# A change to a kernel

A Trainium2 kernel in Tile. Each change is traced through the code before it is run; then its result is given, and at the end why.

## The inputs

From the reference program:

~~~python
kernel_name = 'mk_xattn_ffn_d1_seqx_r2_228e2e'
~~~

The reference program's inputs, by name, type and shape:

~~~text
x: float32 [8, 1024, 1024]
ctx_2048: float32 [8, 64, 1024]
mask_BxS2_bk0: bool [8, 64]
L0_ffn_weight: float32 [1024, 1024]
L0_ffn_lora_A: float32 [8, 16, 1024]
L0_ffn_lora_B: float32 [8, 1024, 16]
L0_ffn_router_w: float32 [8, 1024]
~~~

## The kernel

This version passes the check below. Parts that the changes do not touch are left out, as marked.

~~~python
import math
from contextlib import ExitStack
import concourse.bass as bass
import concourse.tile as tile
from concourse import mybir
from concourse.bass import ts
from concourse.masks import make_identity
from concourse._compat import with_exitstack
F32 = mybir.dt.float32
U32 = mybir.dt.uint32
U8 = mybir.dt.uint8
AF = mybir.ActivationFunctionType
ALU = mybir.AluOpType
AX = mybir.AxisListType
P = 128
# ... lines 16 to 18 left out
@with_exitstack
def kernel_body(
    ctx: ExitStack,
    tc: tile.TileContext,
    x: bass.AP,
    mem: bass.AP,
    mask: bass.AP,
    w_t: bass.AP,
    ar_t: bass.AP,
    lb: bass.AP,
    out: bass.AP,
):
    nc = tc.nc
    B, S, D = x.shape
    M = mem.shape[1]
    O = w_t.shape[1]
    ER = lb.shape[0]
    E = ar_t.shape[1] - ER
    R = ER // E
    KD = D // P
    HB = 512
    NH = O // HB
    NT = B * S // P
    TPB = S // P
    QD = D // 4
    NB = 32
    xf = x.rearrange("b s d -> (b s) d")
    of = out.rearrange("b s d -> (b s) d")
    memf = mem.rearrange("b m d -> (b m) d")
    NP = NT // 2
    NQ = NP // 2
    PPB = TPB // 2
    KH = KD // 2
    HK = KH // 2
    HH = HB // 2
    const = ctx.enter_context(tc.tile_pool(name="const", bufs=1))
    xpool = ctx.enter_context(tc.tile_pool(name="xpool", bufs=5))
    ring = ctx.enter_context(tc.tile_pool(name="ring", bufs=6))
# ... lines 57 to 63 stand in the diff
    ps_pp = ctx.enter_context(tc.tile_pool(name="ps_pp", bufs=6, space=bass.MemoryType.PSUM))
    mm, tt = nc.tensor.matmul, nc.vector.tensor_tensor
    def bank_of(name: str):
        return ps_pp.tile([P, HB], F32, tag="pp", name=name)
    def load_blocked(dst, rows):
        v = rows.rearrange("(t i) d -> i t d", i=NB)
        for q in range(4):
            nc.sync.dma_start(
                out=dst[q * NB : (q + 1) * NB], in_=v[:, :, q * QD : (q + 1) * QD]
            )
    def transpose_blocked(dst, src):
        nc.vector.transpose(
            dst.rearrange("p k (t i) -> p t k i", i=NB),
            src.rearrange("p t (k i) -> p t k i", i=NB),
        )
    xts, xss, mems = {}, {}, {}
    def load_xs(u: int):
        xss[u] = []
        for r in range(2):
            xs = ring.tile([P, 4, QD], F32, tag="ring", name=f"xs_{u}_{r}")
            load_blocked(xs, xf[(2 * u + r) * P : (2 * u + r + 1) * P, :])
            xss[u].append(xs)
    def load_xt(u: int):
        xts[u] = xpool.tile([P, 2, D], F32, tag="xt", name=f"xt_{u}")
        v = xf[2 * u * P : (2 * u + 2) * P, :].rearrange("(j p) d -> p j d", p=P)
        for r in (0, 1) if u < 2 else (slice(0, 2),):
            nc.sync.dma_start(out=xts[u][:, r, :], in_=v[:, r, :])
    def load_mem(b: int, halves=(0, 1)):
        if b not in mems:
            mems[b] = memp.tile([2 * M, D], F32, tag="mem", name=f"mem_{b}")
        for h in halves:
            nc.sync.dma_start(out=mems[b][h * M : (h + 1) * M, :], in_=mem[b])
    art_sb = const.tile([P, KD, ER + E], F32, name="art_sb")
    art_v = ar_t.rearrange("(q k i) c -> q i k c", q=4, i=NB)
    wt_v = w_t.rearrange("(q k i) o -> q i k o", q=4, i=NB)
    blk = {}
    def load_w(kh: int, oh: int):
        w = const.tile([P, KH, HB], F32, name=f"w{kh + 1}{oh + 1}")
        for q in range(4):
            nc.sync.dma_start(
                out=w[q * NB : (q + 1) * NB, :, :],
                in_=wt_v[q][:, kh * KH : (kh + 1) * KH, ts(oh, HB)],
            )
        blk[kh + 1, oh + 1] = w
    load_xt(0)
    load_mem(0, (0,))
    mask_u8 = const.tile([P, B, M], U8, name="mask_u8")
    nc.sync.dma_start(
        out=mask_u8.rearrange("p b m -> p (b m)"),
        in_=mask.rearrange("b m -> (b m)").partition_broadcast(P),
    )
    load_mem(0, (1,))
    for q in range(4):
        nc.sync.dma_start(out=art_sb[q * NB : (q + 1) * NB, :, :], in_=art_v[q])
    load_xt(1)
    load_w(0, 0)
    load_w(1, 1)
    load_w(0, 1)
    lb_sb = const.tile([ER, O], F32, name="lb_sb")
    nc.sync.dma_start(out=lb_sb, in_=lb)
    load_w(1, 0)
    load_xs(2)
    load_xt(2)
    ident = const.tile([P, P], F32, name="ident")
    make_identity(nc, ident)
    eps_sb = const.tile([P, 2], F32, name="eps_sb")
    nc.gpsimd.memset(eps_sb[:, 0:1], EPS)
    nc.gpsimd.memset(eps_sb[:, 1:2], EPS * D)
    iota_e = const.tile([P, 2, E], F32, name="iota_e")
    for e in range(E):
        nc.gpsimd.memset(iota_e[:, :, e : e + 1], float(e))
    biases, valids = {}, {}
    def mask_bias(b: int):
        biases[b] = memp.tile([P, M], F32, tag="bias", name=f"bias_{b}")
        nc.vector.tensor_copy(biases[b], mask_u8[:, b, :])
        valids[b] = memp.tile([P, 1], F32, tag="valid", name=f"valid_{b}")
        nc.vector.tensor_reduce(valids[b], biases[b], AX.X, ALU.max)
        nc.vector.tensor_scalar(biases[b], biases[b], NEG, -NEG, ALU.mult, ALU.add)
    def keep_warm(count: int, src):
        idle = bank_of("idle")
        n = src.shape[-1]
        for _ in range(count):
            mm(idle[:, :n], ident, src, start=True, stop=True)
    def row_stats(mv, src, name: str, parts: int = P):
        st = small.tile([P, D // HB, 6], F32, tag="st", name=f"st_{name}")
        for c in range(D // HB):
# ... lines 150 to 174 stand in the diff
        stds[u] = small.tile([P, 2, 1], F32, tag="std_att", name=f"std_att{u}")
        nc.scalar.activation(
# ... lines 177 to 189 stand in the diff
        nc.vector.tensor_scalar(
            mc[:M].rearrange("p (k q i) -> p k q i", q=4, i=NB) if chunks else mc[:M],
            blocked(m[:M]) if chunks else m[:M],
            mcs[b, "mv"][:M, 0:1],
            None,
            ALU.subtract,
        )
        return mc
    def void_mem(b: int):
# ... lines 199 to 205 stand in the diff
        nc.scalar.copy(mt, tr)
        mem_ts[b, chunks] = mt
    def send_mem(b: int):
        mc = centre_mem(b, False)
        mcs[b] = dram.tile([M, D], F32, tag="md", name=f"md_{b}", bufs=2)
        nc.sync.dma_start(out=mcs[b], in_=mc[:M])
        void_mem(b)
        msr = ring.tile([P, D], F32, tag="ring", name=f"ms_{b}")
        ms = msr[:, : M // NB * QD].rearrange("p (t c) -> p t c", c=QD)
# ... lines 215 to 221 stand in the diff
    def transpose_pe(parts, src, name: str):
        for c in range(2):
            v = bank_of(f"tr_{name}_{c}").rearrange("p (k i) -> p k i", i=P)
            for k in range(KH):
                nc.tensor.transpose(v[:, k, :], src[:, ts(c * KH + k, P)], ident)
            nc.scalar.copy(parts[c], v)
    def xT_tile(u: int, r: int):
        t = ring.tile([P, KD, P], F32, tag="ring", name=f"xT_{u}_{r}")
        x_ts.setdefault(u, []).append(t)
        return t
    def att_turn_pe(u: int, r: int):
        t = xT_tile(u, r)
        transpose_pe((t[:, :KH, :], t[:, KH:, :]), xts[u][:, r, :], f"x{u}_{r}")
    def att_turn(u: int):
        for r in range(2):
            transpose_blocked(xT_tile(u, r), xss[u][r])
    def att_scores(u: int):
        mt = mem_ts[u // PPB, u > 1]
        sct = ps_at.tile([2 * M, P], F32, tag="at", name=f"sct_{u}")
        for k in range(KD):
            for r in range(2):
                mm(
# ... lines 244 to 250 stand in the diff
        nc.vector.reciprocal(sts[u], stds.pop(u))
    def att_sc(u: int):
        sc = ps_at.tile([P, 2, M], F32, tag="at", name=f"sc_{u}")
        nc.tensor.transpose(sc.rearrange("p j m -> p (j m)"), scs.pop(u), ident)
        scs[u] = sc
    def att_exp(u: int):
        b, rstd, sc = u // PPB, sts.pop(u), scs.pop(u)
        s = small.tile([P, 2, M], F32, tag="s", name=f"s_{u}")
        for r in range(2):
            nc.vector.scalar_tensor_tensor(
                s[:, r, :], sc[:, r, :], rstd[:, r, :], biases[b], ALU.mult, ALU.add
            )
        mx = small.tile([P, 2], F32, tag="mx", name=f"mx_{u}")
        nc.vector.tensor_reduce(mx, s, AX.X, ALU.max, negate=True)
        den = small.tile([P, 2], F32, tag="den", name=f"den_{u}")
        for r in range(2):
            nc.scalar.activation(
                s[:, r, :], s[:, r, :], AF.Exp, bias=mx[:, r : r + 1],
                accum_out=den[:, r : r + 1],
            )
        ps[u] = s, den
    def att_divide(u: int):
        s, den = ps[u]
        rden = small.tile([P, 2], F32, tag="rden", name=f"rden_{u}")
        nc.vector.reciprocal(rden, den)
        tt(s, s, rden.unsqueeze(2).to_broadcast([P, 2, M]), ALU.mult)
        ps[u] = s
# ... lines 278 to 284 stand in the diff
        for c in range(NH):
            for r in range(2):
                ro = bank_of(f"ro_{u}_{c}_{r}")
                rows = slice(r * M, (r + 1) * M)
                mm(ro, pts[u][rows, :], m[rows, ts(c, HB)], start=True, stop=True)
                ros[u, c, r] = ro
    def att_add_tile(u: int, r: int):
        for c in range(NH):
            add(u, ros.pop((u, c, r)), r, c)
    def att_add(u: int):
        for r in range(2):
            att_add_tile(u, r)
    nst = {}
    def norm_stats(u: int, r: int, at_once: bool = True):
        mv = small.tile([P, 2], F32, tag=f"mv_ffn{r}", name=f"mv_ffn{u}_{r}")
        row_stats(mv, xts[u][:, r, :], f"ffn{u}_{r}")
        nst[u, r] = mv
        if at_once:
            norm_std(u, r)
    def norm_std(u: int, r: int):
        mv = nst[u, r]
        std = small.tile([P, 1], F32, tag=f"std_ffn{r}", name=f"std_ffn{u}_{r}")
        nc.scalar.activation(std, mv[:, 1:2], AF.Sqrt, bias=eps_sb[:, 0:1])
        nst[u, r] = mv, std
    def norm_rows(u: int, r: int, here: bool):
        mv, std = nst.pop((u, r))
        rstd = small.tile([P, 1], F32, tag=f"rstd_ffn{r}", name=f"rstd_ffn{u}_{r}")
        nc.vector.reciprocal(rstd, std)
        h = ring.tile([P, D], F32, tag="ring", name=f"h_{u}_{r}")
        hss.setdefault(u, []).append(h)
        if here:
            nc.vector.tensor_scalar(
                h.rearrange("p (k q i) -> p k q i", q=4, i=NB), blocked(xts[u][:, r, :]),
                mv[:, 0:1], rstd, ALU.subtract, ALU.mult,
            )
            return
        nmr = small.tile([P, 1], F32, tag=f"nmr{r}", name=f"nmr{u}_{r}")
        nc.vector.scalar_tensor_tensor(nmr, mv[:, 0:1], -1.0, rstd, ALU.mult, ALU.mult)
        nc.scalar.activation(h, xts[u][:, r, :], AF.Identity, bias=nmr, scale=rstd)
    def norm_send(u: int):
        hds[u] = dram.tile([2 * P, D], F32, tag="hd", name=f"hd_{u}")
        hs_in, hss[u] = hss[u], []
        for r in range(2):
            nc.sync.dma_start(out=hds[u][r * P : (r + 1) * P, :], in_=hs_in[r])
        for r in range(2):
# ... lines 330 to 336 stand in the diff
    def rt_turn_pe(u: int, r: int):
        if r == 0:
            h_tiles(u)
        transpose_pe((has[u][:, r], hbs[u][:, r]), hss[u][r], f"h{u}_{r}")
    def rt_turn_tile(u: int, r: int):
        if r == 0:
            h_tiles(u)
        half = KH * NB
        for t, c in ((has[u], 0), (hbs[u], half)):
            transpose_blocked(t[:, r], hss[u][r][:, :, c : c + half])
    def rt_turn(u: int):
# ... lines 348 to 360 stand in the diff
        idx = small.tile([P, 2, 8], U32, tag="idx", name=f"idx_{u}")
        for r in range(2):
            nc.vector.max(top[:, r, :], axl[:, r, ER : ER + E])
        dl = small.tile([P, 2, 1], F32, tag="dl", name=f"dl_{u}")
        tt(dl, top[:, :, 1:2], top[:, :, 0:1], ALU.subtract)
        e2 = small.tile([P, 2, 1], F32, tag="e2", name=f"e2_{u}")
        nc.scalar.activation(e2, dl, AF.Exp)
        for r in range(2):
            nc.vector.max_index(idx[:, r, :], top[:, r, :], axl[:, r, ER : ER + E])
        idf = small.tile([P, 2, 2], F32, tag="idf", name=f"idf_{u}")
        nc.vector.tensor_copy(idf, idx[:, :, 0:2])
        we = small.tile([P, 2, E], F32, tag="we", name=f"we_{u}")
        we2 = small.tile([P, 2, E], F32, tag="we2", name=f"we2_{u}")
        for t, i in ((we, 0), (we2, 1)):
            tt(t, iota_e, idf[:, :, i : i + 1].to_broadcast([P, 2, E]), ALU.is_equal)
        w1 = small.tile([P, 2, 1], F32, tag="w1", name=f"w1_{u}")
        nc.vector.tensor_scalar(w1, e2, 1.0, None, ALU.add)
        nc.vector.reciprocal(w1, w1)
        w2 = small.tile([P, 2, 1], F32, tag="w2", name=f"w2_{u}")
        tt(w2, w1, e2, ALU.mult)
        for t, w in ((we, w1), (we2, w2)):
            tt(t, t, w.to_broadcast([P, 2, E]), ALU.mult)
        tt(we, we, we2, ALU.add)
        for r in range(2):
            ax_e = axl[:, r, :ER].rearrange("p (e r) -> p e r", r=R)
            tt(ax_e, ax_e, we[:, r, :].unsqueeze(2).to_broadcast([P, E, R]), ALU.mult)
    def rt_turn_low_rank(u: int):
        axl = axls.pop(u)
# ... lines 389 to 395 stand in the diff
        def one():
            tt(s1, a21, a22, ALU.add)
            tt(s2, s1, a11, ALU.subtract)
        def two():
            tt(s4, a12, s2, ALU.subtract)
# ... lines 401 to 414 stand in the diff
    def weight_sums(*todo):
        for k in range(KH):
            for o, x1, x2, op in todo:
                tt(o[:, k, :], x1[:, k, :], x2[:, k, :], op)
    quarters = {}
    def quarter(w, i: int, j: int):
        return w[:, i * HK : (i + 1) * HK, j * HH : (j + 1) * HH]
    def quarter_sums(name: str, w):
        b11, b12, b21, b22 = [quarter(w, i, j) for i in (0, 1) for j in (0, 1)]
        q2, q3, q4 = [
            const.tile([P, HK, HH], F32, name=f"{name}_{i}") for i in (2, 3, 4)
        ]
        tt(q3, b22, b12, ALU.subtract)
        tt(q2, q3, b11, ALU.add)
        tt(b12, b12, b11, ALU.subtract)
        tt(q4, b21, q2, ALU.subtract)
        quarters[name] = b11, b21, b22, b12, q2, q3, q4
    def add(u: int, bank, r: int, c: int):
        xc = xts[u][:, r, ts(c, HB)]
        tt(xc, bank, xc, ALU.add)
    def lora(u: int, bank, r: int, c0: int, n: int):
        mm(bank, axwts[u][:, r, :], lb_sb[:, c0 : c0 + n], start=False, stop=True,
# ... lines 437 to 447 stand in the diff
            pps[u] = bank_of(f"b5_{u}"), bank_of(f"ch_{u}")
        b5, chain = pps[u]
# ... lines 450 to 460 stand in the diff
        b5, chain = pps[u]
        if i == 5:
            add(u, b5, 1, 1)
# ... lines 464 to 537 stand in the diff
            out=of[(2 * u + r) * P : (2 * u + r + 1) * P, cols], in_=xts[u][:, r, cols]
        )
    def start():
        keep_warm(8, ident)
        for r in range(2):
            x_stats_vector(0, r)
            att_turn_pe(0, r)
        keep_warm(5, ident)
        turn_mem_pe(0, False)
        mask_bias(0)
        x_std(0)
        void_mem(0)
        keep_warm(2, ident)
        att_rstd(0)
        att_scores(0)
        att_sc(0)
        att_exp(0)
        x_stats_vector(1, 0)
        att_turn_pe(1, 0)
        att_divide(0)
        att_turn_p(0)
        att_readout(0)
        x_stats_vector(1, 1)
        x_std(1)
        att_turn_pe(1, 1)
        att_add_tile(0, 0)
        norm_stats(0, 0)
        att_add_tile(0, 1)
        norm_rows(0, 0, True)
        norm_stats(0, 1)
        att_scores(1)
        keep_warm(2, w11[:, 0, :])
        rt_turn_pe(0, 0)
        norm_rows(0, 1, True)
        att_rstd(1)
        att_sc(1)
        att_exp(1)
        product(0, 1)
        rt_turn_pe(0, 1)
        att_divide(1)
        att_turn_p(1)
        rt_low_rank(0)
        nc.scalar.mul(lb_sb, lb_sb, SCALING)
        product_add(0, 1)
        rt_sums(0)
        att_readout(1)
        weight_sums((t3, w22, w12, ALU.subtract), (t2, t3, w11, ALU.add))
        product(0, 6)
        rt_top(0)
        product_add(0, 6)
        rt_turn_low_rank(0)
        weight_sums((t1, w12, w11, ALU.subtract))
        product(0, 7)
        att_add_tile(1, 0)
        product_add(0, 7)
        norm_stats(1, 0)
        att_add_tile(1, 1)
        norm_rows(1, 0, True)
        norm_stats(1, 1)
        product(0, 5)
        product(0, 8)
        product_add(0, 5)
# ... lines 600 to 602 left out
        product(1, 1)
        product_add(0, 8)
        rt_turn_pe(1, 1)
        x_stats(2)
        att_turn(2)
        product_add(1, 1)
        rt_low_rank(1)
        rt_sums(1)
        att_scores(2)
        load_xs(3)
        load_xt(3)
        load_mem(1)
        product(1, 6, lambda: att_sc(2))
        att_rstd(2)
        att_exp(2)
        att_turn(3)
        rt_top(1)
        product_add(1, 6)
        att_divide(2)
        product(1, 5, lambda: att_turn_p(2), 2)
        rt_turn_low_rank(1)
        weight_sums((t4, w21, t2, ALU.subtract))
        product_add(1, 5)
        product(1, 7)
        product_add(1, 7)
        att_readout(2)
        product(1, 8)
        att_add(2)
        product_add(1, 8)
    def norm(u: int):
        for r in range(2):
            norm_rows(u, r, False)
        norm_send(u)
    def first_joint():
        end = joint_plain(3, 0)
        x_stats(3)
        for r in range(2):
            norm_stats(2, r)
        norm(2)
        end()
        att_scores(3)
        end = joint_plain(3, 1, lambda: att_sc(3))
        att_rstd(3)
        att_exp(3)
        end()
        att_divide(3)
        load_xs(4)
        load_xt(4)
        end = joint_plain(2, 0, lambda: att_turn_p(3), 1)
        mask_bias(1)
        send_mem(1)
        end()
        att_readout(3)
        end = joint_plain(2, 1)
        att_add(3)
        rt_turn(2)
        end()
        for r in range(2):
            norm_stats(3, r)
# ... lines 662 to 787 stand in the diff
                store(p, 1)
        pending.append(last)
    engines = mybir.EngineType
    with tc.manual_schedule(engines={engines.PE, engines.DVE, engines.Activation, engines.SP}):
        start()
        first_joint()
        for q in range(1, NQ):
            quad(2 * q)
        pending.pop()()
_OUT_SHAPE = (8, 1024, 1024)
def kernel(**inputs):
    import numpy as _np
    import concourse.bacc as _bacc
    import concourse.tile as _tile
    from concourse import mybir as _mybir
    from concourse.bass_utils import run_bass_kernel_spmd as _run
    lora_a = _np.asarray(inputs["L0_ffn_lora_A"])
    lora_b = _np.asarray(inputs["L0_ffn_lora_B"])
    n_e, n_r, d_in = lora_a.shape
    router = _np.asarray(inputs["L0_ffn_router_w"])
    laid_out = {
        "x": _np.asarray(inputs["x"]),
        "ctx": _np.asarray(inputs["ctx_2048"]),
        "mask": _np.asarray(inputs["mask_BxS2_bk0"]),
        "w_t": _np.asarray(inputs["L0_ffn_weight"]).T,
        "ar_t": _np.concatenate([lora_a.reshape(n_e * n_r, d_in), router], axis=0).T,
        "lb": lora_b.transpose(0, 2, 1).reshape(n_e * n_r, lora_b.shape[1]),
    }
    nc = _bacc.Bacc("TRN2", target_bir_lowering=False, num_devices=1)
    arrays, args = {}, []
    for name, a in laid_out.items():
        a = _np.ascontiguousarray(a)
        arrays[f"in_{name}_dram"] = a
        args.append(
            nc.dram_tensor(
                f"in_{name}_dram", a.shape, _mybir.dt.from_np(a.dtype), kind="ExternalInput"
            ).ap()
        )
    args.append(
# ... lines 827 to 832 left out
~~~

## The check

Each version is built for the chip and then run in the instruction-level simulator with its race detector on. The run must end, and the outputs must be finite and agree with the reference within bounds. A version can fail by a data race, a semaphore race, a deadlock, NaN or inf, wrong values, a read of memory that it has not written, or a refusal by the build. The simulator fills memory that was never written with NaN and refuses most reads of bytes that still belong to an earlier tile. Tile gives a tile its slot at its first write; tiles of one tag take their slots in the order in which the code first writes them, while other ready work may be reordered; a deadlock over slots is found when the kernel is built. The race detector takes semaphore waits and drains, with what follows from them, as order. Queue order serves between TensorE's matmuls and transposes, except in the row-tile case below; on another engine it does not order a compute instruction's write after an earlier compute instruction's read, whatever the distance. It also counts as data races, when nothing orders them, two engines on one PSUM bank and 32-partition quadrant, reads included; two matmuls from different row tiles of one tiling mode into one bank and quadrant; and two Pool instructions in which different Q7 cores both read or both write the same 16 partitions, the cores being counted from each operand's start partition. A wait on an engine's compute instruction covers its earlier compute instructions. Most reads of SBUF or PSUM bytes last written under another tensor's name are refused, padding included.

## Change 1, to the kernel above

~~~diff
--- before.py
+++ after.py
@@ -57,7 +57,7 @@
     turned = ctx.enter_context(tc.tile_pool(name="turned", bufs=2))
     sums = ctx.enter_context(tc.tile_pool(name="sums", bufs=1))
     memp = ctx.enter_context(tc.tile_pool(name="memp", bufs=2))
-    small = ctx.enter_context(tc.tile_pool(name="small", bufs=2))
+    small = ctx.enter_context(tc.tile_pool(name="small", bufs=1))
     dram = ctx.enter_context(tc.tile_pool(name="dram", bufs=3, space=bass.MemoryType.DRAM))
     ps_at = ctx.enter_context(tc.tile_pool(name="ps_at", bufs=1, space=bass.MemoryType.PSUM))
     ps_rt = ctx.enter_context(tc.tile_pool(name="ps_rt", bufs=1, space=bass.MemoryType.PSUM))
@@ -150,25 +150,35 @@
             nc.vector.bn_stats(st[:parts, c, :], src[:, ts(c, HB)])
         nc.vector.bn_aggr(mv, st[:parts])
     sts, stds = {}, {}
-    def x_stats(u: int):
+    def x_sums(u: int):
         sm = small.tile([P, 2, 1], F32, tag="sm", name=f"sm_{u}")
         nm = small.tile([P, 2, 1], F32, tag="nm", name=f"nm_{u}")
+        for r in range(2):
+            nc.scalar.activation(
+                nowhere, xts[u][:, r, :], AF.Identity, accum_out=sm[:, r, :]
+            )
+        nc.scalar.mul(nm, sm, -1.0 / D)
+        stds[u] = nm
+    def x_squares(u: int):
         ss = small.tile([P, 2, 1], F32, tag="ss", name=f"ss_{u}")
         for r in range(2):
             nc.scalar.activation(
-                junk, xts[u][:, r, :], AF.Identity, accum_out=sm[:, r, :]
-            )
-        nc.scalar.mul(nm, sm, -1.0 / D)
-        for r in range(2):
-            nc.scalar.activation(
-                junk, xts[u][:, r, :], AF.Square, bias=nm[:, r, :], accum_out=ss[:, r, :]
-            )
+                nowhere, xts[u][:, r, :], AF.Square, bias=stds[u][:, r, :],
+                accum_out=ss[:, r, :],
+            )
+        stds[u] = ss
+    def x_root(u: int):
+        ss = stds[u]
         stds[u] = small.tile([P, 2, 1], F32, tag="std_att", name=f"std_att{u}")
         nc.scalar.activation(stds[u], ss, AF.Sqrt, bias=eps_sb[:, 1:2])
+    def x_stats(u: int):
+        x_sums(u)
+        x_squares(u)
+        x_root(u)
     xmv = {}
     def x_stats_vector(u: int, r: int):
         if r == 0:
-            xmv[u] = small.tile([P, 2, 2], F32, tag="mv_att", name=f"mv_att{u}")
+            xmv[u] = small.tile([P, 2, 2], F32, tag="mv_att", name=f"mv_att{u}", bufs=2)
         row_stats(xmv[u][:, r, :], xts[u][:, r, :], f"att{u}_{r}")
     def x_std(u: int):
         mv = xmv.pop(u)
@@ -177,13 +187,50 @@
             stds[u], mv[:, :, 1:2], AF.Sqrt, bias=eps_sb[:, 1:2], scale=float(D)
         )
     junk = const.tile([P, D], mybir.dt.bfloat16, name="junk")
+    nowhere = junk
+    fts = {}
+    def f_sums(u: int):
+        sm = small.tile([P, 2, 1], F32, tag="smf", name=f"smf_{u}")
+        nm = small.tile([P, 2, 1], F32, tag="nmf", name=f"nmf_{u}")
+        for r in range(2):
+            nc.scalar.activation(
+                nowhere, xts[u][:, r, :], AF.Identity, accum_out=sm[:, r, :]
+            )
+        nc.scalar.mul(nm, sm, -1.0 / D)
+        fts[u] = nm
+    def f_squares(u: int):
+        nm = fts[u]
+        ss = small.tile([P, 2, 1], F32, tag="ssf", name=f"ssf_{u}")
+        for r in range(2):
+            nc.scalar.activation(
+                nowhere, xts[u][:, r, :], AF.Square, bias=nm[:, r, :], accum_out=ss[:, r, :]
+            )
+        fts[u] = nm, ss
+    def f_std(u: int):
+        nm, ss = fts[u]
+        std = small.tile([P, 2, 1], F32, tag="stdf", name=f"stdf_{u}")
+        nc.scalar.activation(std, ss, AF.Sqrt, bias=eps_sb[:, 0:1], scale=1.0 / D)
+        fts[u] = nm, std
+    def f_rows(u: int):
+        nm, std = fts.pop(u)
+        rstd = small.tile([P, 2, 1], F32, tag="rstdf", name=f"rstdf_{u}")
+        nc.vector.reciprocal(rstd, std)
+        nmr = small.tile([P, 2, 1], F32, tag="nmrf", name=f"nmrf_{u}")
+        tt(nmr, nm, rstd, ALU.mult)
+        for r in range(2):
+            h = ring.tile([P, D], F32, tag="ring", name=f"h_{u}_{r}")
+            hss.setdefault(u, []).append(h)
+            nc.scalar.activation(
+                h, xts[u][:, r, :], AF.Identity, bias=nmr[:, r, :], scale=rstd[:, r, :]
+            )
+        norm_send(u)
     def blocked(src):
         return src.rearrange("p (q k i) -> p k q i", q=4, i=NB)
     mcs, mem_ts = {}, {}
     def centre_mem(b: int, chunks: bool):
         m = mems[b]
         if (b, "mv") not in mcs:
-            mv = small.tile([P, 2], F32, tag="mv_mem", name=f"mv_mem_{b}")
+            mv = small.tile([P, 2], F32, tag="mv_mem", name=f"mv_mem_{b}", bufs=2)
             row_stats(mv[:M], m[:M], f"mem_{b}", M)
             mcs[b, "mv"] = mv
         mc = ring.tile([P, D], F32, tag="ring", name=f"memc_{b}_{chunks}")
@@ -199,7 +246,7 @@
         nc.scalar.activation(mems[b], mems[b], AF.Identity, scale=valids[b])
     def turn_mem_pe(b: int, chunks: bool):
         mc = centre_mem(b, chunks)
-        mt = memp.tile([P, KD, M], F32, tag="memT", name=f"memT_{b}_{chunks}")
+        mt = memp.tile([P, KD, M], F32, tag="memT", name=f"memT_{b}_{chunks}", bufs=1)
         tr = ps_at.tile([P, KD, M], F32, tag="at", name=f"trm_{b}_{chunks}")
         for k in range(KD):
             nc.tensor.transpose(tr[:, k, :], mc[:M, ts(k, P)], ident[:M, :M])
@@ -215,7 +262,7 @@
         load_blocked(ms, mcs[b])
         mcs[b, "ms"] = ms
     def turn_mem(b: int):
-        mt = memp.tile([P, KD, M], F32, tag="memT", name=f"memT_{b}_True")
+        mt = memp.tile([P, KD, M], F32, tag="memT", name=f"memT_{b}_True", bufs=1)
         transpose_blocked(mt, mcs[b, "ms"])
         mem_ts[b, True] = mt
     x_ts, scs, ps, pts, ros, hds, hss = {}, {}, {}, {}, {}, {}, {}
@@ -244,7 +291,7 @@
                     sct[r * M : (r + 1) * M, :], mt[:, k, :], x_ts[u][r][:, k, :],
                     start=(k == 0), stop=(k == KD - 1),
                 )
-        scs[u] = small.tile([2 * M, P], F32, tag="tp", name=f"scts_{u}")
+        scs[u] = small.tile([2 * M, P], F32, tag="tp", name=f"scts_{u}", bufs=2)
         nc.scalar.copy(scs[u], sct)
     def att_rstd(u: int):
         sts[u] = small.tile([P, 2, 1], F32, tag="rstd_att", name=f"rstd_att{u}")
@@ -278,7 +325,7 @@
     def att_turn_p(u: int):
         ptp = ps_at.tile([2 * M, P], F32, tag="at", name=f"ptp_{u}")
         nc.tensor.transpose(ptp, ps.pop(u).rearrange("p j m -> p (j m)"), ident)
-        pts[u] = small.tile([2 * M, P], F32, tag="tp", name=f"pt_{u}")
+        pts[u] = small.tile([2 * M, P], F32, tag="tp", name=f"pt_{u}", bufs=2)
         nc.scalar.copy(pts[u], ptp)
     def att_readout(u: int):
         m = mems[u // PPB]
@@ -330,7 +377,7 @@
             hs = ring.tile([P, 4, QD], F32, tag="ring", name=f"hs_{u}_{r}")
             load_blocked(hs, hds[u][r * P : (r + 1) * P, :])
             hss[u].append(hs)
-    has, hbs, axls, axwts, sms = {}, {}, {}, {}, {}
+    has, hbs, pas, axls, axwts, sms = {}, {}, {}, {}, {}, {}
     def h_tiles(u: int):
         has[u] = turned.tile([P, 2, KH, P], F32, tag="hA", name=f"hA_{u}")
         hbs[u] = turned.tile([P, 2, KH, P], F32, tag="hB", name=f"hB_{u}", bufs=3)
@@ -348,13 +395,18 @@
         for r in range(2):
             rt_turn_tile(u, r)
     def rt_low_rank(u: int):
-        axls[u] = small.tile([P, 2, ER + E], F32, tag="axl", name=f"axl_{u}", bufs=1)
-        pa = ps_rt.tile([P, 2, ER + E], F32, tag="rt", name=f"pa_{u}")
-        for r in range(2):
-            for k in range(KD):
-                h = (has[u] if k < KH else hbs[u])[:, r, k % KH, :]
-                mm(pa[:, r, :], h, art_sb[:, k, :], start=(k == 0), stop=(k == KD - 1))
-        nc.scalar.copy(axls[u], pa)
+        for r in range(2):
+            rt_low_rank_tile(u, r)
+    def rt_low_rank_tile(u: int, r: int):
+        if r == 0:
+            pas[u] = ps_rt.tile([P, 2, ER + E], F32, tag="rt", name=f"pa_{u}")
+        pa = pas[u]
+        for k in range(KD):
+            h = (has[u] if k < KH else hbs[u])[:, r, k % KH, :]
+            mm(pa[:, r, :], h, art_sb[:, k, :], start=(k == 0), stop=(k == KD - 1))
+        if r == 1:
+            axls[u] = small.tile([P, 2, ER + E], F32, tag="axl", name=f"axl_{u}", bufs=1)
+            nc.scalar.copy(axls[u], pas.pop(u))
     def rt_top(u: int):
         axl = axls[u]
         top = small.tile([P, 2, 8], F32, tag="top", name=f"top_{u}")
@@ -389,7 +441,7 @@
         trw = ps_rt.tile([ER, 2, P], F32, tag="rt", name=f"trw_{u}")
         for r in range(2):
             nc.tensor.transpose(trw[:, r, :], axl[:, r, :ER], ident)
-        axwts[u] = small.tile([ER, 2, P], F32, tag="axwt", name=f"axwt_{u}")
+        axwts[u] = small.tile([ER, 2, P], F32, tag="axwt", name=f"axwt_{u}", bufs=2)
         nc.scalar.copy(axwts[u], trw)
     def block_sums(outs, a11, a12, a21, a22):
         s1, s2, s3, s4 = outs
@@ -401,14 +453,18 @@
             tt(s3, a11, a21, ALU.subtract)
         return one, two
     def rt_sums(u: int):
-        outs = [
-            sums.tile([P, KH, P], F32, tag=f"s{i}", name=f"s{i}_{u}", bufs=1 if i < 4 else 2)
-            for i in range(1, 5)
+        sms[u] = sums.tile([P, 2, KH, P], F32, tag="s14", name=f"s14_{u}", bufs=2)
+        s2, s3 = [
+            sums.tile([P, 2, HK, P], F32, tag=f"s{i}", name=f"s{i}_{u}").rearrange(
+                "p h k i -> p (h k) i"
+            )
+            for i in (2, 3)
         ]
+        outs = sss[u] = sms[u][:, 0], s2, s3, sms[u][:, 1]
         ha, hb = has[u], hbs[u]
         for do in block_sums(outs, ha[:, 0], hb[:, 0], ha[:, 1], hb[:, 1]):
             do()
-        sms[u] = outs
+    sss = {}
     w11, w21, w22, w12 = blk[1, 1], blk[2, 1], blk[2, 2], blk[1, 2]
     t2, t3, t4 = [const.tile([P, KH, HB], F32, name=f"t{i}") for i in (2, 3, 4)]
     t1 = w12
@@ -437,11 +493,13 @@
            skip_group_check=True)
     def block(bank, a, w, start: bool, between=None, after: int = 0):
         n = a.shape[1]
+        if between and not isinstance(between, dict):
+            between = {after: between}
         for k in range(n):
             mm(bank, a[:, k, :], w[:, k, :], start=(start and k == 0), stop=(k == n - 1),
                skip_group_check=True)
-            if k == after and between:
-                between()
+            if between and k in between:
+                between[k]()
     pps = {}
     def product(u: int, i: int, between=None, after: int = 0):
         if i == 1:
@@ -450,11 +508,11 @@
         if i == 1:
             block(chain, has[u][:, 0], w11, True, between, after)
         elif i == 5:
-            block(b5, sms[u][0], t1, True, between, after)
+            block(b5, sms[u][:, 0], t1, True, between, after)
         elif i == 6:
-            block(chain, sms[u][1], t2, False, between, after)
+            block(chain, sss[u][1], t2, False, between, after)
         elif i == 7:
-            block(chain, sms[u][2], t3, False, between, after)
+            block(chain, sss[u][2], t3, False, between, after)
         else:
             lora(u, chain, 1, HB, HB)
     def product_add(u: int, i: int):
@@ -464,74 +522,82 @@
             add(u, b5, 0, 1)
         else:
             add(u, chain, *{1: (0, 0), 6: (0, 1), 7: (1, 0), 8: (1, 1)}[i])
-    L2 = {2: (0, 0), 3: (0, 1), 4: (1, 0)}
+    L2 = {2: (0, 0), 3: (0, 1), 4: (1, 0), 5: (None, 1)}
     def joint_plain(i: int, p: int, between=None, after: int = 0):
         r, c = L2[i]
         bank = bank_of(f"j{i}_{p}")
         a, w = {
-            2: (hbs[p][:, 0], w21), 3: (sms[p][3], w22), 4: (hbs[p][:, 1], t4)
+            2: (hbs[p][:, 0], w21), 3: (sms[p][:, 1], w22), 4: (hbs[p][:, 1], t4)
         }[i]
         block(bank, a, w, True, between, after)
         lora(p, bank, r, c * HB, HB)
         return lambda: add(p, bank, r, c)
     jss = {}
     def joint_sums(i: int, u: int):
-        both = i != 3
+        tags = "s2", "s3", "q3", "q4"
         outs = [
-            sums.tile([P, 2, HK, P], F32, tag=f"q{j}", name=f"q{j}_{i}_{u}")
-            for j in range(1, 5)
+            sums.tile([P, 2, HK, P], F32, tag=t, name=f"{t}_j{i}_{u}") for t in tags
         ]
-        if both:
-            up, lo = hbs[u], hbs[u + 1]
-            do = block_sums(
-                outs, up[:, :, :HK], up[:, :, HK:], lo[:, :, :HK], lo[:, :, HK:]
-            )
-            for r, j in ((0, 2), (1, 4)):
-                jss[j] = [o[:, r] for o in outs]
-        else:
-            up, lo = sms[u][3], sms[u + 1][3]
-            outs = [o[:, 0] for o in outs]
-            do = block_sums(outs, up[:, :HK], up[:, HK:], lo[:, :HK], lo[:, HK:])
-            jss[3] = outs
-        return do
-    def joint(i: int, u: int, early=(), fill=()):
+        of_pair = sms if i == 5 else hbs
+        up, lo = of_pair[u], of_pair[u + 1]
+        for r, j in ((0, 5), (1, 3)) if i == 5 else ((0, 2), (1, 4)):
+            jss[j] = [o[:, r] for o in outs]
+        return block_sums(
+            outs, up[:, :, :HK], up[:, :, HK:], lo[:, :, :HK], lo[:, :, HK:]
+        )
+    def joint(i: int, u: int, hooks):
         v = u + 1
         r, c = L2[i]
-        up = {
-            2: lambda p: hbs[p][:, 0], 3: lambda p: sms[p][3], 4: lambda p: hbs[p][:, 1]
-        }[i]
-        a, d = up(u), up(v)
+        a, d = [
+            {2: hbs[p][:, 0], 3: sms[p][:, 1], 4: hbs[p][:, 1], 5: sms[p][:, 0]}[i]
+            for p in (u, v)
+        ]
         s1, s2, s3, s4 = jss.pop(i)
-        b11, b21, b22, q1, q2, q3, q4 = quarters[{2: "w21", 3: "w22", 4: "t4"}[i]]
+        name = {2: "w21", 3: "w22", 4: "t4", 5: "t1"}[i]
+        b11, b21, b22, q1, q2, q3, q4 = quarters[name]
         lower, upper = bank_of(f"jl{i}_{u}"), bank_of(f"ju{i}_{u}")
         p2, p5, p4, chain = [b[:, k * HH : (k + 1) * HH] for b in (upper, lower) for k in (0, 1)]
+        def to_x(p, src, first: int, n: int):
+            cols = slice(c * HB + first, c * HB + first + n)
+            if r is None:
+                xc = xts[p][:, :, cols]
+                src = src.unsqueeze(1).to_broadcast([P, 2, n])
+            else:
+                xc = xts[p][:, r, cols]
+            tt(xc, src, xc, ALU.add)
         def part(p, k: int, src):
-            xc = xts[p][:, r, c * HB + k * HH : c * HB + (k + 1) * HH]
-            tt(xc, src, xc, ALU.add)
+            to_x(p, src, k * HH, HH)
+        def low(p, bank, k: int):
+            if r is not None:
+                lora(p, bank, r, c * HB + k * HH, HH)
+        def hook(step: int):
+            for do in hooks.get(step, ()):
+                do()
         block(p4, d[:, HK:], q4, True)
-        lora(v, p4, r, c * HB, HH)
-        for do in early[:1]:
-            do()
+        low(v, p4, 0)
+        hook(1)
         block(chain, a[:, :HK], b11, True)
         part(u, 0, chain)
-        for do in early[1:]:
-            do()
+        hook(2)
         block(p2, a[:, HK:], b21, True)
-        lora(u, p2, r, c * HB, HH)
+        low(u, p2, 0)
+        hook(3)
         block(p5, s1, q1, True)
         part(v, 1, p5)
+        hook(4)
         block(chain, s2, q2, False)
         part(u, 1, chain)
-        for do in fill:
-            do()
+        hook(5)
         block(p5, s4, b22, False)
-        lora(u, p5, r, c * HB + HH, HH)
+        low(u, p5, 1)
+        hook(6)
         block(chain, s3, q3, False)
         part(v, 0, chain)
-        add(u, upper, r, c)
+        to_x(u, upper, 0, HB)
+        hook(7)
         def end():
-            lora(v, chain, r, c * HB + HH, HH)
-            add(v, lower, r, c)
+            low(v, chain, 1)
+            to_x(v, lower, 0, HB)
         return end
     def store(u: int, r: int, cols=slice(0, D)):
         nc.sync.dma_start(
@@ -662,126 +728,149 @@
         norm(3)
         store(0, 0)
         store(1, 0)
-        rt_low_rank(2)
+        load_xs(5)
         x_stats(4)
         quarter_sums("w22", w22)
         end = joint_plain(4, 0)
+        turn_mem(1)
+        att_turn(4)
+        end()
+        att_scores(4)
         rt_sums(2)
-        turn_mem(1)
-        end()
-        end = joint_plain(4, 1)
-        att_turn(4)
-        quarter_sums("w21", w21)
+        end = joint_plain(4, 1, lambda: att_sc(4), 1)
+        att_rstd(4)
+        att_exp(4)
+        quarter_sums("t1", t1)
+        att_divide(4)
         def last():
             end()
             for p in (0, 1):
                 store(p, 1)
+            att_turn_p(4)
         pending.append(last)
     pending = []
     def quad(u: int):
-        v, n, m = u + 1, u + 2, u + 3
+        v, n, m, f = [u + i for i in range(1, 5)]
         more = n < NP
-        far = n + 2 < NP
-        b = n // PPB + 1
-        new_mem = (n + 2) % PPB == 0 and b < B
+        far = f < NP
+        b = f // PPB
+        new_mem = far and f % PPB == 0
         product(u, 1)
         pending.pop()()
+        product_add(u, 1)
         if more:
             load_xt(m)
         if new_mem:
             load_mem(b)
-        product_add(u, 1)
-        if more:
-            att_scores(n)
-        product(u, 6, (lambda: att_sc(n)) if more else None)
-        if more:
-            att_rstd(n)
-            att_exp(n)
+        rt_low_rank_tile(u, 0)
         rt_turn(v)
-        if more:
-            load_xs(m)
+        product(u, 6)
+        if more:
+            att_turn(m)
         product_add(u, 6)
-        if more:
-            att_divide(n)
-        product(u, 5, (lambda: att_turn_p(n)) if more else None, 2)
+        if far:
+            load_xs(f)
+            load_xt(f)
+        rt_low_rank_tile(u, 1)
+        product(u, 7)
         rt_top(u)
-        product_add(u, 5)
-        product(u, 7, lambda: rt_turn_low_rank(u), 1)
+        if more:
+            x_sums(m)
+            x_squares(m)
         product_add(u, 7)
-        rt_low_rank(v)
+        if more:
+            att_readout(n)
+            att_scores(m)
+            rt_turn_low_rank(u)
+            att_add(n)
         rt_sums(v)
-        if u == 2:
-            quarter_sums("t4", t4)
-        if more:
-            x_stats(m)
-        product(u, 8)
-        product_add(u, 8)
-        if more:
-            att_readout(n)
-            att_turn(m)
-        product(v, 1)
-        if more:
-            att_add(n)
-            norm_stats(n, 0, False)
-        product_add(v, 1)
-        if more:
-            norm_stats(n, 1, False)
-            att_scores(m)
-            for r in range(2):
-                norm_std(n, r)
-        product(v, 6, (lambda: att_sc(m)) if more else None)
-        if more:
-            att_rstd(m)
-            att_exp(m)
-            norm(n)
-            if far:
-                load_xs(n + 2)
-                load_xt(n + 2)
-        product_add(v, 6)
-        if more:
-            att_divide(m)
-        rt_top(v)
-        product(v, 5, (lambda: att_turn_p(m)) if more else None, 2)
-        product_add(v, 5)
-        product(v, 7, lambda: rt_turn_low_rank(v), 1)
-        for do in joint_sums(3, u):
-            do()
-        product_add(v, 7)
         if new_mem:
             mask_bias(b)
             send_mem(b)
+        if u == 2:
+            quarter_sums("w21", w21)
+        if more:
+            product(v, 1, {1: lambda: product(u, 8), 2: lambda: att_sc(m)})
+            product_add(u, 8)
+            product_add(v, 1)
+            rt_low_rank_tile(v, 0)
+            x_root(m)
+            att_rstd(m)
+            f_sums(n)
+            att_exp(m)
+            att_divide(m)
+            product(v, 6, lambda: att_turn_p(m), 2)
+            f_squares(n)
+            f_std(n)
+        else:
+            product(v, 1, {0: lambda: rt_turn_low_rank(u), 2: lambda: product(u, 8)})
+            product_add(u, 8)
+            product_add(v, 1)
+            rt_low_rank_tile(v, 0)
+            product(v, 6)
+        if far:
+            att_turn(f)
+        product_add(v, 6)
+        rt_low_rank_tile(v, 1)
+        product(v, 7)
+        rt_top(v)
+        if more:
+            f_rows(n)
+        if new_mem:
+            turn_mem(b)
+        product_add(v, 7)
+        one, two = joint_sums(5, u)
+        one()
         if more:
             att_readout(m)
-        product(v, 8)
-        product_add(v, 8)
-        if more:
+        if far:
+            x_sums(f)
+            att_scores(f)
+        if u == 2:
+            quarter_sums("t4", t4)
+        if more:
+            rt_turn_low_rank(v)
             att_add(m)
-        turns = [lambda r=r: rt_turn_tile(n, r) for r in range(2)] if more else []
-        end = joint(3, u, (), turns[:1])
+        two()
+        def low_v():
+            product(v, 8)
+            product_add(v, 8)
+        if more:
+            hooks = {1: [low_v]}
+        else:
+            hooks = {1: [lambda: rt_turn_low_rank(v)], 3: [low_v]}
+        if far:
+            x_squares(f)
+            x_root(f)
+            hooks[3] = [lambda: att_sc(f)]
+            hooks[5] = [lambda: att_rstd(f), lambda: att_exp(f)]
+        end_5 = joint(5, u, hooks)
+        hooks = {1: [end_5]}
+        if more:
+            f_sums(m)
+            f_squares(m)
+            f_std(m)
+            hooks[5] = [lambda: rt_turn(n)]
+        if far:
+            hooks[1].append(lambda: att_divide(f))
+            hooks[3] = [lambda: att_turn_p(f)]
+        end_3 = joint(3, u, hooks)
         one, two = joint_sums(2, u)
         one()
-        stats = [lambda r=r: norm_stats(m, r) for r in range(2)] if more else []
-        end = joint(2, u, (end, two), turns[1:] + stats)
-        if more:
-            norm(m)
-            rt_low_rank(n)
-            end()
+        hooks = {1: [end_3], 2: [two]}
+        if more:
+            hooks[5] = [lambda: f_rows(m)]
+        end_2 = joint(2, u, hooks)
+        def rows_0():
+            end_2()
             for p in (u, v):
                 store(p, 0)
-            rt_sums(n)
-        if new_mem:
-            turn_mem(b)
-        if far:
-            x_stats(n + 2)
-            end_4 = joint(4, u, (), [lambda: att_turn(n + 2)])
-        elif more:
-            end_4 = joint(4, u)
-        else:
-            def end_2():
-                end()
-                for p in (u, v):
-                    store(p, 0)
-            end_4 = joint(4, u, [end_2])
+            if m + 2 < NP:
+                load_xs(m + 2)
+        hooks = {1: [rows_0]}
+        if more:
+            hooks[5] = [lambda: rt_sums(n)]
+        end_4 = joint(4, u, hooks)
         def last():
             end_4()
             for p in (u, v):
~~~

### Trace

1. Hunks in order.
- `small` goes from 2 slots per tag to 1; `mv_att`, `mv_mem`, `tp`, `axwt` get `bufs=2`; `memT` gets `bufs=1`.
- `x_stats` splits into `x_sums`, `x_squares`, `x_root`; `nowhere = junk`.
- New `f_sums`, `f_squares`, `f_std`, `f_rows` (tags `smf`, `nmf`, `ssf`, `stdf`, `rstdf`, `nmrf`, `ring`).
- `rt_low_rank` splits per tile; `pas[u]` holds tag `rt` across calls.
- `rt_sums`: s1 and s4 share `s14` (2 slots); `s2`, `s3` are reshaped.
- `block` takes hook dicts; `product` is re-indexed.
- `joint_sums` uses tags `s2`, `s3`, `q3`, `q4`; new joint 5 with `r=None` and a broadcast add.
- `first_joint` and `quad` are reordered.

2. Sizes. B=8, S=1024, O=1024, NH=2. With D=1024, which `add` implies: KD=8, KH=4, HK=2, HH=256, NP=32, PPB=4, NQ=16, u=2..30. PE, DVE, Activation and SP follow code order under `manual_schedule`, so a slot freed by a later instruction of the writer's own engine would deadlock.

3. Is a one-slot `small` tag rewritten before its last reader, in `start` and `first_joint`?
- `std_att0` is read by `att_rstd(0)` before `x_std(1)`.
- `s_0` is read by `att_turn_p(0)` before `att_exp(1)`.
- `mv_ffn1`/`std_ffn1` of pair 0 are read by `norm_rows(0, 1, True)` before `norm_stats(1, 1)`.
- `x_stats(2)` follows `att_rstd(1)`, `x_stats(3)` follows `att_rstd(2)`, `x_stats(4)` follows `att_rstd(3)`.
- Lines 600 to 602 are left out; `rt_turn_pe(1, 1)` needs pair 1's `norm_rows` before it.
- `s_4` is read by `att_turn_p(4)` in `last`, ahead of `att_exp(5)`.
No cycle forms in the printed lines.

4. Same question in `quad`. Order: `x_sums(m)`, `x_squares(m)`, `x_root(m)`, `att_rstd(m)`, `att_exp(m)`, `att_turn_p(m)`, then the same chain for f. Each ends before the next starts. `f_sums(n)` to `f_rows(n)` ends before `f_sums(m)`; `f_rows(m)` runs in joint 2. Tag `tp`: `pt_n` is read at `att_readout(n)`, then `scts_m`, `pt_m`, `att_readout(m)`, `scts_f`, `pt_f`; at most two are live.

5. `memT` with one slot. `memT_0_False` is read by scores 0 and 1; the True version for batch 0 falls in the left-out lines. `turn_mem(1)` follows `att_scores(3)`. In quad(6): m=9, f=10. new_mem needs f%4==0, so u=4 (f=8, b=2): `att_scores(7)` comes early, `turn_mem(2)` later, `att_scores(8)` after it. Closed. `bias`, `valid`, `mem` keep 2 slots; `mask_bias(2)` takes `bias_0`'s slot, last read at `att_exp(3)`.

6. PSUM `at` and `rt`, one slot each. `at`: `sct_m`, `sc_m` (read by `att_exp(m)`), `ptp_m`, `sct_f`, `sc_f`, `ptp_f`, each read before the next write in code. `rt`: `pa_u` is copied at tile 1, `trw_u` follows, then `pa_v`, `trw_v`. In the last quad `rt_turn_low_rank(u)` fires at k=0 of `product(v, 1)`, before `pa_v`. Both groups of `pa` share a bank, but r=0 is complete before r=1's start, and a start clears only bits. `axl_v` is written after `rt_turn_low_rank(u)` has read `axl_u`.

7. Tag `pp`, six slots. `product(u, 1)` names `b5_u` and `ch_u`, but `quad` no longer calls product 5, so `b5_u` is never written and takes no slot, since a slot comes at first write. Nothing reads it: `product_add` reads b5 only for `i == 5`. Peak at `att_readout(n)`: `ch_u` plus four `ro` is 5; the previous `jl4` was freed by `last`, `ju4` inside its joint. At `att_readout(m)`: `ch_v` plus four. Joint 5: `ch_v`, `jl5`, `ju5`. Later joints: the previous lower bank plus two. Within six.

8. Accumulation bits in joint 5. The Trainium skill, "PSUM — Partial Sum Buffer", states that a first matmul clears the bits of the whole bank. Upper bank: p2 starts and, with no lora, is finished; p5 starts afterwards and accumulates `s4, b22`. Lower: p4 is finished, chain starts, then accumulates twice. In joints 2 to 4 `low(v, p4, 0)` and `low(u, p2, 0)` come before the second start. No open group loses bits.

9. Values. Product 5 must be added to column half 1 of both rows; `to_x` with `c=1`, `r=None` broadcasts over r, with one PSUM input only. With a, d from `sms[p][:, 0]` and quarters of `t1`, sums come from `outs[:, 0]` on `sms[u][:, :, :HK]`, matching; `jss[3]` takes index 1, s4. `block_sums` reads row 0 and row 1 of `s14` as [P,2,HK,P], the shape of `outs`. Lora: (0,0) in joint 2, (0,1) in 3, (1,0) in 4, (1,1) in product 8. Product 8 accumulates on the chain after product 7 was added; TensorE runs it in the middle of `ch_v`, another bank. `quarter_sums("t1", t1)` changes `w12` in place after `product(1, 5)` and after t2..t4 were formed. `w21` is changed after `joint_plain(2, 1)`, `t4` in quad(2) after `joint_plain(4, 1)`. `f_std` gives sqrt(ss/D+EPS); `nmr = nm*rstd` is −mean·rstd. Correct.

10. Tags `s2`, `s3` shared. `rt_sums(v)` follows `product(u, 7)`. `joint_sums(5)`'s writes follow `product(v, 7)`. `one()` of `joint_sums(2)` follows joint 3's blocks. `rt_sums(n)` fires at hook 5 of joint 4, writing `s2` and `s3`. In `joint_sums`, tag `s2` is outs[0] (joint's s1) and tag `s3` is outs[1] (joint's s2). Those are read by `block(p5, s1, q1)` and `block(chain, s2, q2)`, both before hook 5; the later blocks read `q4`, `q3`. Closed by `hook(5)`'s position.

11. `hA` (2 slots), `hB` (3). `rt_turn(n)` in joint 3: `hA_u` is long dead; `hB_u`, `hB_v`, `hB_n` are three. `rt_turn(v)` of the next quad needs `hB_u` or `hB_v` freed, both done by joint 4. `axwt_u` of the next quad follows `end_4`.

12. `xt`, five slots. quad(2): `load_xt(5)` follows stores of 0 and 1; live 2..5, then 6. In quad(4) `last` stores 2 and 3, then `load_xt(7)`, `load_xt(8)`. Five live, with the freeing stores earlier on SP.

13. `ring`, six slots, in steady state. Entry: `hs_v`(2), `xs_m`(2). `rt_turn(v)` and `att_turn(m)` give `xT_m`(2); `xs_f`(2) makes 4; `att_scores(m)` frees two. `send_mem`: `memc`, `ms`; 4, then 3. `att_turn(f)`: 5, then 3. `f_rows(n)`: `h`(2) makes 5; `hs` loads wait for the `h` stores issued earlier on SP, which need nothing later. `att_scores(f)` frees `xT_f`; `rt_turn(n)` frees `hs_n`; `f_rows(m)` peaks at 4; `load_xs(m + 2)` gives 4. In `first_joint`, `load_xs(5)`: live `xs_4`(2), `ms_1`, `hs_3`(2) is 5, so two more make 7. `xs_5_1` waits for `turn_mem(1)` on DVE. That follows `quarter_sums("w22")` and needs `ms_1`, loaded earlier, and the `memT` slot, last read by `att_scores(3)`. The next SP work is `store(p, 1)`. `att_turn(4)` then needs a slot for `xT_4_0`: live are `xs_4`(2), `hs_3`(2), `xs_5`(2) = 6 if `xs_5_1` takes `ms_1`'s slot, and it must, being first written before `xT_4_0` in code order. `xs_4` is freed only by `att_turn(4)` itself, `hs_3` by `rt_turn(3)` in quad(2), `xs_5` by `att_turn(5)`; all later on DVE. No slot can come free: a cycle.

14. Recount. `norm(3)` creates `h_3`(2) and `hs_3`(2); `hs_2` went in `rt_turn(2)`. `xs_4` was loaded earlier in `first_joint`. The old code loaded `xs_5` only after `att_turn(4)`, so it held 4 plus `xT_4`(2) = 6. The new count is 7 at `xT_4_0`. Lines 14 of steady state differ, since `xs_f` is turned before `xs_{m+2}` loads.

15. Weighing. Values, bits and the other tags close. The `ring` shortage at `xT_4_0`, caused by the early `load_xs(5)`, holds on every schedule. The forecast is a slot deadlock found at build.

Verdict before the run: it deadlocks (chance of passing: 10 in 100).

### Result

The version deadlocked.

~~~text
DeadlockException: Deadlock detected!
Tile xT_4_0_993 (needed by I-994, InstStreamTranspose from kernel.py::75) is waiting for a slot of tag 'ring' of pool 'ring' (bufs=6); all of that tag's slots are held by hs_3_0_946, hs_3_1_951, xs_4_0_849, xs_4_1_854, xs_5_0_958, xs_5_1_963.
If the tiles on a line above must be live at the same time, raise bufs= for their tag or give some of them another tag.
  line 918, in kernel: with _tile.TileContext(nc) as tc:
~~~

## Trying a fix

Steps 13 and 14 found it: `xT_4_0` is refused because `hs_3_0`, `hs_3_1`, `xs_4_0`, `xs_4_1`, `xs_5_0` and `xs_5_1` hold all 6 slots of `ring`. The early `load_xs(5)` set it off; it must follow `att_turn(4)`, which frees `xs_4`.

~~~diff
--- before.py
+++ after.py
@@ -729,5 +729,4 @@
         store(0, 0)
         store(1, 0)
-        load_xs(5)
         x_stats(4)
         quarter_sums("w22", w22)
@@ -735,4 +734,5 @@
         turn_mem(1)
         att_turn(4)
+        load_xs(5)
         end()
         att_scores(4)
~~~

At `att_turn(4)` the ring now holds `xs_4`, `hs_3` and `xT_4`, two each, since `turn_mem(1)` has freed `ms_1`: exactly 6. `xs_5` then takes the slots of `xs_4`, and `quad(2)` still enters with `hs_3` and `xs_5`. The recounted quads peak at 6 with loads waiting only on earlier work. The risk left is a fault that the deadlock hid: the never-written `b5` tiles, or left-out lines. Chance of passing: 85 in 100.

The patched version passed the check.

The run confirms the repair on the check; the patched version was not run on a chip. It cures the shortage and gives up only the early issue of the `xs_5` loads. "exactly 6" in the forecast is an upper count: `xs_4_0` is free before `xT_4_1` is written, so five slots are needed at a time. The never-written `b5` tiles pass too.

## Why change 1 failed

The deciding rule is the check's: tiles of one tag are first written in code order, so a waiting tile needs a holder whose last use does not itself come after that tile's writer. Here all the holders were released only by VectorE transposes at or behind the waiting one, in an order fixed by `manual_schedule`. Before the change the load for pair 5 stood in `quad(2)` after `rt_turn(v)`, so `att_turn(4)` met four holders.

On a chip. The build stops while the instructions are being ordered, so no program exists and nothing reaches a chip.

The trace in hindsight. Step 13 decided it, naming the holders and the waiting tile. Step 2's "NQ=16, u=2..30" holds, with NP = 64 // 2 = 32, and so does step 13's steady count "5, then 3" at `att_turn(f)`, its 5 as an upper count: `xs_f` (2), `ms` and `xT_f` (2) make 5, then 3. Step 14's "4 plus `xT_4`(2) = 6" for the old code is an upper count too, for the reason given after the try. Step 5's remark that the True `memT` of batch 0 falls in left-out lines was a guess, and step 3 leaned on lines 600 to 602. The patched version differs from the failing one only in where `load_xs(5)` stands, so its pass bears out the conclusions of steps 3 to 12, step 7's on the unwritten `b5_u` included.

To carry over. When a load into a shared-tag pool is moved earlier, list the tag's live tiles at each later first write and check that one holder is released by an instruction that does not itself have to follow the waiting writer, for instance one ahead of it in its engine's fixed order.
